# A change to a kernel

A Trainium2 kernel in raw Bass. Each change is traced through the code before it is run; then its result is given, and at the end why.

## The inputs

From the reference program:

~~~python
kernel_name = 'mk_adj_resnorm_d1_adj_r2_8797a3'
_drawn_inputs = setup_inputs
def setup_inputs(seed: int=0):
    np.random.seed(seed)
    _w = jnp.asarray
    def _rec_inputs():
        import jax
        import jax.numpy as jnp
        _gk = jax.random.key(seed)
        x = -0.0002928 + 1 * jax.random.normal(jax.random.fold_in(_gk, 1), (8, 1024, 128), jnp.float32)
        _w = (1.0 + jnp.arange(1024, dtype=jnp.float32)) ** (-0.5)
        _w = _w / _w.mean()
        _pij = jnp.clip(0.0078125 * _w[:, None] * _w[None, :], 0.0, 1.0)
        _a = jax.random.uniform(jax.random.fold_in(_gk, 2), (8, 1024, 1024)) < _pij
        _af = _a.astype(jnp.float32)
        adj = _af
        _nm = jnp.ones((8, 1024), dtype=bool)
        nodemask = jnp.where(_nm, 1.0, 0.0).astype(jnp.float32)
        return (x, adj, nodemask)
    x, adj, nodemask = _rec_inputs()
    def _L0_gnn_setup():
        import jax, jax.numpy as jnp
        import numpy as np
        B, N, C, L = (32, 512, 128, 4)
        def _gru_cell(m, h, w_ih, w_hh, b_ih, b_hh):
            gx = m @ w_ih.T + b_ih
            gh = h @ w_hh.T + b_hh
            xr, xz, xn = jnp.split(gx, 3, axis=-1)
            hr, hz, hn = jnp.split(gh, 3, axis=-1)
            r = jax.nn.sigmoid(xr + hr)
            z = jax.nn.sigmoid(xz + hz)
            n = jnp.tanh(xn + r * hn)
            return (1.0 - z) * n + z * h
        key = jax.random.key(seed)
        ks = jax.random.split(key, 8)
        x = jax.random.normal(ks[0], (B, N, C), dtype=jnp.float32)
        adj = jax.random.randint(ks[1], (B, N, N), 0, 2).astype(jnp.float32)
        mask = jnp.ones((B, N), dtype=jnp.float32)
        s = 1.0 / np.sqrt(C)
        weight = jax.random.uniform(ks[2], (L, C, C), minval=-s, maxval=s, dtype=jnp.float32)
        w_ih = jax.random.uniform(ks[3], (L, 3 * C, C), minval=-s, maxval=s, dtype=jnp.float32)
        w_hh = jax.random.uniform(ks[4], (L, 3 * C, C), minval=-s, maxval=s, dtype=jnp.float32)
        b_ih = jax.random.uniform(ks[5], (L, 3 * C), minval=-s, maxval=s, dtype=jnp.float32)
        b_hh = jax.random.uniform(ks[6], (L, 3 * C), minval=-s, maxval=s, dtype=jnp.float32)
        return {'x': x, 'adj': adj, 'mask': mask, 'weight': weight, 'w_ih': w_ih, 'w_hh': w_hh, 'b_ih': b_ih, 'b_hh': b_hh}
    _L0_gnn_all = _L0_gnn_setup()
    _L0_gnn_in = {k: v for k, v in _L0_gnn_all.items() if k in ('weight', 'w_ih', 'w_hh', 'b_ih', 'b_hh')}
    del _L0_gnn_all
    return {'x': x, 'adj': adj, 'nodemask': nodemask, 'L0_gnn_weight': _L0_gnn_in['weight'], 'L0_gnn_w_ih': _L0_gnn_in['w_ih'], 'L0_gnn_w_hh': _L0_gnn_in['w_hh'], 'L0_gnn_b_ih': _L0_gnn_in['b_ih'], 'L0_gnn_b_hh': _L0_gnn_in['b_hh']}
def setup_inputs(seed=0):
    import zlib
    import numpy as np
    out = dict(_drawn_inputs(seed))
    spreads = {}
    factors = {}
    for name, (base, spread) in spreads.items():
        noise = np.random.default_rng([zlib.crc32(name.encode()), seed]).standard_normal(out[name].shape)
        drawn = base * np.exp(spread * noise) if base else spread * noise
        out[name] = jnp.asarray(drawn.astype(out[name].dtype))
    for name, factor in factors.items():
        out[name] = (out[name] * factor).astype(out[name].dtype)
    return out
~~~

## The kernel

This version passes the check below. Parts that the changes do not touch are left out, as marked.

~~~python
from contextlib import ExitStack
import concourse.bass as bass
from concourse import mybir
F32 = mybir.dt.float32
F32R = mybir.dt.float32r
I32 = mybir.dt.int32
ALU = mybir.AluOpType
ACT = mybir.ActivationFunctionType
AX = mybir.AxisListType
P = 128
EPS = 1e-5
def gnn_kernel(nc, x, adj, nodemask, weight, w_ih, w_hh, b_ih, b_hh, out):
    B, N, C = x.shape
    L = weight.shape[0]
    NB = N // P
    H = N // 2
    HB = NB // 2
    G = 3
    PAIRS = B // 2
    STEPS = 2 * L
    HS = 2 * STEPS
    HS_IN = HS - 4
    LOWBITS = 0xFFF
    ctx = ExitStack()
    with ctx:
        def sb(name, shape, dt=F32):
            return ctx.enter_context(nc.sbuf_tensor(name, shape, dt))
        def sem(name):
            return ctx.enter_context(nc.semaphore(name))
        adj_hi = sb("adj_hi", [P, 2, NB, N], F32R)
        adj_in = sb("adj_in", [P, NB, N])
        x_in = sb("x_in", [P, 2, NB, C])
        y = sb("y", [P, 2, NB, C])
        nat_hi = sb("nat_hi", [P, 2, NB, C], F32R)
        nat_lo = sb("nat_lo", [P, 2, NB, C], F32R)
# ... lines 36 to 40 left out
        work = sb("work", [P, 4, 2, H])
        r_sb, z_sb, t_sb, n_sb = (work[:, i] for i in range(4))
        wx_hi = sb("wx_hi", [P, L, G * C], F32R)
        wx_lo = sb("wx_lo", [P, L, G * C], F32R)
        wh_hi = sb("wh_hi", [P, L, G * C], F32R)
        wh_lo = sb("wh_lo", [P, L, G * C], F32R)
        ident = sb("ident", [P, P])
        ones = sb("ones", [P, 1])
        act_scratch = sb("act_scratch", [P, 1])
        bias = sb("bias", [P, 2, L * G])
        bsum = sb("bsum", [P, L * G])
        mask = sb("mask", [P, B * NB])
# ... lines 53 to 60 left out
        p_S = [ctx.enter_context(nc.psum_tensor(f"p_S{h}", [P, H], F32)) for h in range(2)]
        p_r = ctx.enter_context(nc.psum_tensor("p_r", [P, H], F32))
        p_z = ctx.enter_context(nc.psum_tensor("p_z", [P, H], F32))
        p_hn = ctx.enter_context(nc.psum_tensor("p_hn", [P, H], F32))
        p_xn = ctx.enter_context(nc.psum_tensor("p_xn", [P, H], F32))
        p_tr = [ctx.enter_context(nc.psum_tensor(f"p_tr{h}", [P, HB, P], F32)) for h in range(2)]
        p_start = [(p_S[0], p_S[1], p_hn), (p_r, p_z, p_xn)]
        def flat(t):
            return t[:, :, :].rearrange("p a b -> p (a b)")
        places_start = [work[:, 0:2].rearrange("p a b c -> p (a b c)")[:, 0:N], hT[:, 1],
                        y[:, 0].rearrange("p a b -> p (a b)"), y[:, 1].rearrange("p a b -> p (a b)")]
        w_nat = [t[:, 0:(1 + 2 * G) * C].rearrange("p (q d) -> p q d", d=C) for t in places_start]
        w_tr = work[:, 2].rearrange("p a b -> p (a b)")[:, 0:2 * (1 + G) * C].rearrange("p (l d) -> p l d", l=2)
        bias_rows, mask_rows = (t[:, N - P:N] for t in places_start[0:2])
        ident_zero = sem("ident_zero")
        ident_made = sem("ident_made")
        rows_in = sem("rows_in")
# ... lines 78 to 80 left out
        start_joined = sem("start_joined")
        start_hi = sem("start_hi")
        start_lo = sem("start_lo")
        rows_tr = sem("rows_tr")
        rows_out = sem("rows_out")
        adj_loaded = [sem(f"adj_loaded{j}") for j in range(NB)]
        adj_ready = sem("adj_ready")
        adj_checked = sem("adj_checked")
        low_zero = sem("low_zero")
        ones_made = sem("ones_made")
        x_loaded = [sem(f"x_loaded{s}") for s in range(2)]
        y_loaded = [sem(f"y_loaded{s}") for s in range(2)]
        out_stored = [sem(f"out_stored{s}") for s in range(2)]
        xnat_hi = sem("xnat_hi")
        xnat_lo = sem("xnat_lo")
# ... lines 96 to 145 left out
        CHAIN = 5
# ... lines 147 to 149 left out
        out_v = out.rearrange("b (j p) c -> b p j c", p=P)
        def pairs(eng, body):
            body(0, True, False)
            with eng.Fori(1, PAIRS - 1) as p:
                body(p, False, False)
            body(PAIRS - 1, False, True)
        def general(eng, body, stores=False):
            eng.wait_ge(y_normed, B)
            eng.wait_ge(flag_made, 1)
            with eng.If(eng.value_load(flag[0:1, 0:1], min_val=0, max_val=1) != 0):
                with eng.Fori(0, B) as b:
                    body(b)
                if stores:
                    eng.wait_ge(out_stored[1], 16 * (PAIRS + B))
        def half(h):
            return slice(h * H, (h + 1) * H)
        block = ctx.enter_context(nc.Block())
        @block.sync
        def _(sp):
            def load_layer(l):
                sp.dma_start(w_nat[l][:, 0], weight[l]).then_inc(w_in[l], 16)
                sp.dma_start(w_nat[l][:, 1:1 + G], w_ih[l].rearrange("(q p) d -> p q d", p=P)).then_inc(w_in[l], 16)
                sp.dma_start(w_nat[l][:, 1 + G:], w_hh[l].rearrange("(q p) d -> p q d", p=P)).then_inc(w_in[l], 16)
            for l in range(L):
                load_layer(l)
            sp.dma_start(bias_rows[0:L * G], b_ih.rearrange("l (q p) -> (l q) p", p=P)).then_inc(rows_in, 16)
            sp.dma_start(bias_rows[L * G:2 * L * G], b_hh.rearrange("l (q p) -> (l q) p", p=P)).then_inc(rows_in, 16)
            sp.dma_start(mask_rows[0:B * NB], nodemask.rearrange("b (j p) -> (b j) p", p=P)).then_inc(rows_in, 16)
            sp.dma_start(x_in[:, 0], x_v[0]).then_inc(x_loaded[0], 16)
            for j in range(NB):
                sp.dma_start(adj_in[:, j], adj_v[0, j]).then_inc(adj_loaded[j], 16)
            sp.dma_start(x_in[:, 1], x_v[1]).then_inc(x_loaded[1], 16)
            for j in range(NB):
                sp.wait_ge(adj_ready, j + 1)
                sp.wait_ge(adj_checked, j + 1)
                sp.dma_start(adj_in[:, j], adj_v[1, j]).then_inc(adj_loaded[j], 16)
            def next_adj(p, s):
                for j in range(NB):
                    sp.wait_ge(adj_checked, NB * (2 * p + 1 + s) + j + 1)
                    sp.wait_ge(adj_ready, NB * (2 * p + 1 + s) + j + 1)
                    sp.dma_start(adj_in[:, j], adj_v[2 * p + 2 + s, j]).then_inc(adj_loaded[j], 16)
            def store(p, s):
                sp.wait_ge(y_normed, 2 * p + s + 1)
                sp.dma_start(out_v[2 * p + s], y[:, s]).then_inc(out_stored[s], 16)
            def body(p, first, last):
                if first:
                    sp.wait_ge(start_tr, L)
                else:
                    store(p - 1, 1)
                for s in range(2):
                    if not first:
                        sp.wait_ge(out_stored[s], 16 * p)
                    sp.dma_start(y[:, s], x_v[2 * p + s]).then_inc(y_loaded[s], 16)
                if not last:
                    next_adj(p, 0)
                    for s in range(2):
                        sp.wait_ge(x_tr, 4 * p + 2 * s + 2)
                        sp.wait_ge(xnat_lo, 2 * p + s + 1)
                        sp.dma_start(x_in[:, s], x_v[2 * p + 2 + s]).then_inc(x_loaded[s], 16)
                    next_adj(p, 1)
                store(p, 0)
            pairs(sp, body)
            store(PAIRS - 1, 1)
            for s in range(2):
                sp.wait_ge(out_stored[s], 16 * PAIRS)
            def graph(b):
                sp.dma_start(adj_in[:, :, :], adj_v[b].rearrange("j p n -> p j n")).then_inc(g_loaded, 16)
                sp.dma_start(x_in[:, 0], x_v[b]).then_inc(g_loaded, 16)
                sp.wait_ge(out_stored[1], 16 * PAIRS + 16 * b)
                sp.dma_start(y[:, 0], x_v[b]).then_inc(g_loaded, 16)
                sp.wait_ge(g_normed, b + 1)
                sp.dma_start(out_v[b], y[:, 0]).then_inc(out_stored[1], 16)
            general(sp, graph, stores=True)
        @block.tensor
        def _(pe):
            pe.wait_ge(ident_made, 1)
            def transpose_weights(l):
                pi, ph, pj = p_start[l % 2]
                pe.wait_ge(w_in[l], 48)
                if l >= 2:
                    pe.wait_ge(start_lo, l - 1)
                nc.tensor.transpose(pj[:, G * C:(G + 1) * C], w_nat[l][:, 0], ident[:, :])
                for q in range(G):
                    nc.tensor.transpose(pi[:, q * C:(q + 1) * C], w_nat[l][:, 1 + q], ident[:, :])
                for q in range(G):
                    last = nc.tensor.transpose(ph[:, q * C:(q + 1) * C], w_nat[l][:, 1 + G + q], ident[:, :])
                last.then_inc(start_tr, 1)
            def join_weights(l):
                pi, ph, pj = p_start[l % 2]
                pe.wait_ge(start_copied, l + 1)
                nc.tensor.matmul(pj[:, 0:G * C], w_tr[:, l % 2, 0:C], w_tr[:, l % 2, C:],
                                 start=True, stop=True).then_inc(start_joined, 1)
            transpose_weights(0)
            for l in range(L):
                if l + 1 < L:
                    transpose_weights(l + 1)
                join_weights(l)
            pe.wait_ge(start_lo, L)
            pe.wait_ge(rows_in, 48)
            nc.tensor.transpose(p_hn[:, 0:2 * L * G], bias_rows[0:2 * L * G], ident[0:2 * L * G, 0:2 * L * G])
            nc.tensor.transpose(p_xn[:, 0:B * NB], mask_rows[0:B * NB], ident[0:B * NB, 0:B * NB]).then_inc(rows_tr, 1)
            def transpose_x(p, s, first):
                pe.wait_ge(x_loaded[s], 16 * (p + 1))
                for h in range(2):
                    if not first:
                        pe.wait_ge(y_added, 4 * (p - 1) + 2 * s + h + 1)
                    elif s == 1:
                        pe.wait_ge(xT_done, h + 1)
                    for i in range(HB):
                        last = nc.tensor.transpose(p_tr[h][:, i, :], x_in[:, s, h * HB + i], ident[:, :])
                    last.then_inc(x_tr, 1)
            def transpose_h(p, g, h):
                pe.wait_ge(h_new, HS * p + 2 * g + h + 1)
                if g == STEPS - 1:
                    pass
                for i in range(HB):
                    n0 = h * H + i * P
                    last = nc.tensor.transpose(p_tr[h][:, i, :], hT[:, g % 2, n0:n0 + P], ident[:, :])
                last.then_inc(h_tr, 1)
            def aggregate(p, g, first):
                l, s = divmod(g, 2)
                if first and l == 0:
                    pe.wait_ge(xnat_lo, s + 1)
                    for j in range(NB):
                        pe.wait_ge(adj_ready, NB * s + j + 1)
                        for h in range(2):
                            nc.tensor.matmul(p_S[h][:, :], nat_hi[:, s, j], adj_hi[:, s, j, half(h)],
                                             start=(j == 0), stop=False)
                            last = nc.tensor.matmul(p_S[h][:, :], nat_lo[:, s, j], adj_hi[:, s, j, half(h)],
                                                    start=False, stop=(j == NB - 1))
                            if j == NB - 1:
                                last.then_inc(s_done, 1)
                    return
                if l == 0:
                    pe.wait_ge(xnat_lo, 2 * p + s + 1)
                else:
                    pe.wait_ge(nat_split, HS_IN * p + 2 * (g - 2) + 2)
                for h in range(2):
                    for j in range(NB):
                        if l == 0 and h == 0:
                            pe.wait_ge(adj_ready, NB * (2 * p + s) + j + 1)
                        for part in (nat_hi, nat_lo):
                            last = nc.tensor.matmul(p_S[h][:, :], part[:, s, j], adj_hi[:, s, j, half(h)],
                                                    start=(j == 0 and part is nat_hi),
                                                    stop=(j == NB - 1 and part is nat_lo))
                    last.then_inc(s_done, 1)
            def product(bank, w, l, q, v, start, stop):
                w_h, w_l = w
                v_h, v_l = v
                cols = slice(q * C, (q + 1) * C)
                nc.tensor.matmul(bank[:, :], w_h[:, l, cols], v_h, start=start, stop=False)
                nc.tensor.matmul(bank[:, :], w_h[:, l, cols], v_l, start=False, stop=False)
                return nc.tensor.matmul(bank[:, :], w_l[:, l, cols], v_h, start=False, stop=stop)
            def gates(p, g, h, first):
# ... lines 304 to 318 left out
                if prior:
                    pe.wait_ge(t_mul, HS * p + k)
                product(p_hn, (wh_hi, wh_lo), l, 2, state, True, True).then_inc(hn_done, 1)
                pe.wait_ge(s_split, HS * p + k + 1)
                product(p_r, (wx_hi, wx_lo), l, 0, fed, False, True).then_inc(r_done, 1)
                if prior:
                    pe.wait_ge(t_add, HS * p + k)
                product(p_xn, (wx_hi, wx_lo), l, 2, fed, True, True).then_inc(xn_done, 1)
                product(p_z, (wx_hi, wx_lo), l, 1, fed, False, True).then_inc(z_done, 1)
            def transpose_former(p, g, h, first):
                if g == 0:
                    if not first:
                        pe.wait_ge(xT_done, 4 * p + h + 1)
                        transpose_h(p - 1, STEPS - 1, h)
                else:
                    if g == 1:
                        pe.wait_ge(xT_done, 4 * p + 2 + h + 1)
                    else:
                        pe.wait_ge(nat_split, HS_IN * p + 2 * (g - 2) + h + 1)
                    transpose_h(p, g - 1, h)
            def body(p, first, last):
                for g in range(STEPS):
                    if g < 2:
                        transpose_x(p, g, first)
                    aggregate(p, g, first)
                    if g == 0 and first:
                        pe.wait_ge(rows_out, 2)
                    for h in range(2):
                        transpose_former(p, g, h, first)
                        gates(p, g, h, first)
            pairs(pe, body)
            pe.wait_ge(low_red, 1)
            pe.wait_ge(r_act, HS * PAIRS)
            nc.tensor.matmul(p_r[0:1, 0:1], lowf[:, 0:1], ones[:, 0:1], start=True, stop=True).then_inc(low_sum, 1)
            for h in range(2):
                pe.wait_ge(y_added, 4 * (PAIRS - 1) + h + 1)
# ... lines 355 to 393 left out
        def _(act):
            def copy(dst, src):
                return nc.scalar.activation(dst, src, ACT.Copy)
            act.wait_ge(ones_made, 1)
            nc.scalar.activation(act_scratch[:, :], ones[:, :], ACT.Sigmoid)
            def split_weights(l):
                pi, ph, pj = p_start[l % 2]
                act.wait_ge(start_tr, l + 1)
                copy(wh_hi[:, l], ph[:, 0:G * C])
                act.wait_ge(start_joined, l + 1)
                copy(wx_hi[:, l], pj[:, 0:G * C]).then_inc(start_hi, 1)
            for l in range(L):
                split_weights(l)
            def take_adj(p, s, j):
                act.wait_ge(adj_loaded[j], 16 * (2 * p + s + 1))
                copy(adj_hi[:, s, j], adj_in[:, j]).then_inc(adj_ready, 1)
            def split_x(p, s, first):
                act.wait_ge(x_loaded[s], 16 * (p + 1))
                if not first:
                    act.wait_ge(s_done, HS * (p - 1) + 2 * (STEPS - 2 + s) + 2)
                copy(nat_hi[:, s], x_in[:, s]).then_inc(xnat_hi, 1)
            def take_xT(p, s):
                for h in range(2):
                    act.wait_ge(x_tr, 4 * p + 2 * s + h + 1)
                    copy(hT[:, s, half(h)], flat(p_tr[h]))
                    copy(hT_hi[:, s, half(h)], flat(p_tr[h])).then_inc(xT_hi, 1)
            def take_former(p, g, h):
                act.wait_ge(h_tr, HS * p + 2 * g + h + 1)
                copy(nat_hi[:, g % 2, h * HB:(h + 1) * HB], p_tr[h][:, :, :]).then_inc(nat_hi_made, 1)
            def gate(dst, bank, done, made, func, b, p, k):
                act.wait_ge(done, HS * p + k + 1)
                nc.scalar.activation(dst, bank, func, bias=b).then_inc(made, 1)
            def s_high(p, g, h):
                act.wait_ge(s_done, HS * p + 2 * g + h + 1)
                copy(S_hi[:, h], p_S[h][:, :]).then_inc(s_hi_made, 1)
            def h_high(p, g, h):
                act.wait_ge(h_new, HS * p + 2 * g + h + 1)
                copy(hT_hi[:, g % 2, half(h)], hT[:, g % 2, half(h)]).then_inc(h_hi_made, 1)
            def body(p, first, last):
                for g in range(STEPS):
                    l, s = divmod(g, 2)
                    blocks = {0: ((p, 1), ((), (0, 1), (2, 3, 4), (5, 6, 7)) if first
                                  else ((), (3, 4), (5, 6), (7,))),
                              STEPS - 2: ((p + 1, 0), ((), (0,), (1,), (2, 3, 4))),
                              STEPS - 1: ((p + 1, 0), ((5,), (6,), (7,), ()))}
                    graph_of, places = blocks.get(g, (None, ((),) * 4))
                    if last and g:
                        places = ((),) * 4
                    def fill(n):
                        for j in places[n]:
                            take_adj(*graph_of, j)
                    if l == 0 and not (first and g == 0):
                        take_xT(p, s)
                    s_high(p, g, 0)
                    if 1 <= g <= STEPS - 2:
                        h_high(p, g - 1, 1)
                    if g == 0:
                        split_x(p, 1, first)
                    elif g == STEPS - 1 and not last:
                        split_x(p + 1, 0, False)
                    fill(0)
                    s_high(p, g, 1)
                    if 1 <= g <= STEPS - 2:
                        take_former(p, g - 1, 0)
                    fill(1)
                    for h in range(2):
                        k = 2 * g + h
                        gate(r_sb[:, h], p_r[:, :], r_done, r_act, ACT.Sigmoid, bsum[:, G * l:G * l + 1], p, k)
                        gate(z_sb[:, h], p_z[:, :], z_done, z_act, ACT.Sigmoid, bsum[:, G * l + 1:G * l + 2], p, k)
                        if h == 0 and 1 <= g <= STEPS - 2:
                            take_former(p, g - 1, 1)
                        gate(n_sb[:, h], t_sb[:, h], t_add, n_act, ACT.Tanh, bias[:, 0, G * l + 2:G * l + 3], p, k)
                        if h == 0:
                            fill(2)
                    if l < L - 1:
                        h_high(p, g, 0)
                    fill(3)
                    if g == STEPS - 1 and not last:
                        for j in range(3):
                            take_adj(p + 1, 1, j)
            split_x(0, 0, True)
            take_xT(0, 0)
            for j in range(NB):
                take_adj(0, 0, j)
            act.wait_ge(rows_out, 2)
            pairs(act, body)
            def graph(b):
                for h in range(2):
                    act.wait_ge(g_xtr, 2 * b + h + 1)
                    copy(hT[:, 0, half(h)], flat(p_tr[h])).then_inc(g_xT, 1)
                for l in range(L):
                    for h in range(2):
                        act.wait_ge(g_s, 2 * L * b + 2 * l + h + 1)
                        copy(g_S[:, half(h)], p_S[h][:, :]).then_inc(g_s_out, 1)
                    for h in range(2):
                        m = 2 * L * b + 2 * l + h
                        act.wait_ge(g_gates, m + 1)
                        nc.scalar.activation(r_sb[:, 0], p_r[:, :], ACT.Sigmoid, bias=bsum[:, G * l:G * l + 1])
                        nc.scalar.activation(z_sb[:, 0], p_z[:, :], ACT.Sigmoid,
                                             bias=bsum[:, G * l + 1:G * l + 2]).then_inc(g_rz, 1)
                        act.wait_ge(g_dve, CHAIN * m + 2)
                        nc.scalar.activation(n_sb[:, 0], t_sb[:, 0], ACT.Tanh,
                                             bias=bias[:, 0, G * l + 2:G * l + 3]).then_inc(g_n, 1)
            general(act, graph)
        @block.vector
        def _(dve):
            def lo(dst, src, hi):
                return nc.vector.tensor_tensor(dst, src, hi.bitcast(F32), ALU.subtract)
            nc.vector.memset(ones[:, :], 1.0).then_inc(ones_made, 1)
            nc.vector.memset(low[:, :], 0).then_inc(low_zero, 1)
            dve.wait_ge(low_zero, 1)
            def copy_weights(l):
                pi, ph, pj = p_start[l % 2]
                dve.wait_ge(start_tr, l + 1)
                if l >= 2:
                    dve.wait_ge(start_joined, l - 1)
                nc.vector.tensor_copy(w_tr[:, l % 2, 0:C], pj[:, G * C:(G + 1) * C])
                nc.vector.tensor_copy(w_tr[:, l % 2, C:], pi[:, 0:G * C]).then_inc(start_copied, 1)
            copy_weights(0)
            for l in range(L):
                pi, ph, pj = p_start[l % 2]
                if l == 0:
                    copy_weights(1)
                dve.wait_ge(start_hi, l + 1)
                lo(wh_lo[:, l], ph[:, 0:G * C], wh_hi[:, l])
                lo(wx_lo[:, l], pj[:, 0:G * C], wx_hi[:, l]).then_inc(start_lo, 1)
                if l + 2 < L:
                    copy_weights(l + 2)
            dve.wait_ge(rows_tr, 1)
            nc.vector.tensor_copy(bias[:, :, :].rearrange("p a b -> p (a b)"), p_hn[:, 0:2 * L * G]).then_inc(rows_out, 1)
            nc.vector.tensor_copy(mask[:, :], p_xn[:, 0:B * NB])
            dve.wait_ge(rows_out, 1)
            nc.vector.tensor_tensor(bsum[:, :], bias[:, 0], bias[:, 1], ALU.add).then_inc(rows_out, 1)
            def check_adj(p, s, j, first=False):
                dve.wait_ge(adj_loaded[j], 16 * (2 * p + s + 1))
                if not (first and s == 0 and j == 0):
                    dve.wait_ge(adj_checked, NB * (2 * p + s) + j)
                nc.vector.tensor_tensor(low[:, :], low[:, :], adj_in[:, j].bitcast(I32),
                                        ALU.bitwise_or).then_inc(adj_checked, 1)
            def split_x(p, s):
                dve.wait_ge(xnat_hi, 2 * p + s + 1)
                lo(nat_lo[:, s], x_in[:, s], nat_hi[:, s]).then_inc(xnat_lo, 1)
            def take_xT(p, s):
                for h in range(2):
                    dve.wait_ge(xT_hi, 4 * p + 2 * s + h + 1)
                    lo(hT_lo[:, s, half(h)], flat(p_tr[h]), hT_hi[:, s, half(h)]).then_inc(xT_done, 1)
            def take_former(p, g, h):
                dve.wait_ge(nat_hi_made, HS_IN * p + 2 * g + h + 1)
                lo(nat_lo[:, g % 2, h * HB:(h + 1) * HB], p_tr[h][:, :, :],
                   nat_hi[:, g % 2, h * HB:(h + 1) * HB]).then_inc(nat_split, 1)
            def residual(p, s, h):
                if h == 0:
                    dve.wait_ge(y_loaded[s], 16 * (p + 1))
                dve.wait_ge(h_tr, HS * p + 2 * (STEPS - 2 + s) + h + 1)
                for i in range(HB):
                    j = h * HB + i
# ... lines 550 to 558 left out
            def wait_stats(p, s, h):
                dve.wait_ge(y_stats, 4 * p + 2 * s + h + 1)
            def moments(s, h):
                for j in range(h * HB, (h + 1) * HB):
                    last = nc.vector.bn_aggr(mv[:, s, j], stats[:, j])
                if h == 1:
                    last.then_inc(y_aggr, 1)
            def variance_eps(p, s):
                dve.wait_ge(y_aggr, 2 * p + s + 1)
                nc.vector.tensor_scalar(vare[:, s], mv[:, s, :, 1], EPS, None, ALU.add).then_inc(var_eps, 1)
            def normalise(p, s):
                dve.wait_ge(rstd_made, 2 * p + s + 1)
                for j in range(NB):
                    last = nc.vector.tensor_scalar(y[:, s, j], y[:, s, j], mv[:, s, j, 0:1], rstd[:, s, j:j + 1],
                                                   ALU.subtract, ALU.mult)
                last.then_inc(y_normed, 1)
            def s_low(p, g, h):
                dve.wait_ge(s_hi_made, HS * p + 2 * g + h + 1)
                lo(S_lo[:, h], p_S[h][:, :], S_hi[:, h]).then_inc(s_split, 1)
            def new_state(p, g, h):
                dve.wait_ge(d_mul, HS * p + 2 * g + h + 1)
                nc.vector.tensor_tensor(hT[:, g % 2, half(h)], n_sb[:, h], t_sb[:, h], ALU.add).then_inc(h_new, 1)
            def h_low(p, g, h):
                dve.wait_ge(h_hi_made, HS_IN * p + 2 * g + h + 1)
                lo(hT_lo[:, g % 2, half(h)], hT[:, g % 2, half(h)], hT_hi[:, g % 2, half(h)]).then_inc(h_split, 1)
            def mask_low():
                dve.wait_ge(adj_checked, B * NB)
                nc.vector.tensor_scalar(low[:, :], low[:, :], LOWBITS, None, ALU.bitwise_and).then_inc(low_masked, 1)
                dve.wait_ge(low_masked, 1)
                nc.vector.tensor_reduce(lowf[:, :], low[:, :], AX.X, ALU.max).then_inc(low_red, 1)
            def body(p, first, last):
                checks = [(p, 1, j) for j in range(NB)] + [(p + 1, 0, j) for j in range(NB) if not last]
                def fill(g):
                    if g and checks:
                        check_adj(*checks.pop(0))
                for g in range(STEPS):
                    l, s = divmod(g, 2)
                    ended = (p, 0) if g == STEPS - 1 else (p - 1, 1) if g == 0 and not first else None
                    if g:
                        new_state(p, g - 1, 1)
                    elif not first:
                        new_state(p - 1, STEPS - 1, 1)
                    if l == 0 and not (first and g == 0):
                        take_xT(p, s)
                    s_low(p, g, 0)
                    if g < 2 and not first:
                        normalise(p - 1, g)
                    if 1 <= g <= STEPS - 2:
                        h_low(p, g - 1, 1)
                    if g == 0:
                        split_x(p, 1)
                    elif g == STEPS - 1 and not last:
                        split_x(p + 1, 0)
                    fill(g)
                    s_low(p, g, 1)
                    for h in range(2):
                        k = 2 * g + h
                        if h == 0:
                            if ended:
                                residual(*ended, 0)
                                wait_stats(*ended, 0)
                            elif g:
                                take_former(p, g - 1, 0)
                        dve.wait_ge(hn_done, HS * p + k + 1)
                        dve.wait_ge(r_act, HS * p + k + 1)
                        nc.vector.scalar_tensor_tensor(t_sb[:, h], p_hn[:, :], bias[:, 1, G * l + 2:G * l + 3],
                                                       r_sb[:, h], ALU.add, ALU.mult).then_inc(t_mul, 1)
                        if ended:
                            moments(ended[1], h)
                        dve.wait_ge(xn_done, HS * p + k + 1)
                        dve.wait_ge(t_mul, HS * p + k + 1)
                        nc.vector.tensor_tensor(t_sb[:, h], p_xn[:, :], t_sb[:, h], ALU.add).then_inc(t_add, 1)
                        if h == 0:
                            if ended:
                                residual(*ended, 1)
                                wait_stats(*ended, 1)
                            elif g:
                                take_former(p, g - 1, 1)
                            fill(g)
                    if ended:
                        variance_eps(*ended)
                    new_state(p, g, 0)
                    if l < L - 1:
                        h_low(p, g, 0)
                    fill(g)
                    if last and g == STEPS // 2:
                        mask_low()
            split_x(0, 0)
            take_xT(0, 0)
            for j in range(NB):
                check_adj(0, 0, j, True)
            pairs(dve, body)
            new_state(PAIRS - 1, STEPS - 1, 1)
            dve.wait_ge(low_sum, 1)
            nc.vector.tensor_scalar(flag[0:1, :], p_r[0:1, 0:1], 0.0, None, ALU.is_gt).then_inc(flag_made, 1)
            for h in range(2):
                residual(PAIRS - 1, 1, h)
# ... lines 656 to 660 left out
            def graph(b):
                for l in range(L):
                    for h in range(2):
# ... lines 664 to 668 left out
                        dve.wait_ge(g_dve, CHAIN * m + 1)
                        nc.vector.tensor_tensor(t, p_xn[:, :], t, ALU.add).then_inc(g_dve, 1)
                        dve.wait_ge(g_n, m + 1)
                        nc.vector.tensor_tensor(t, hT[:, 0, half(h)], n, ALU.subtract).then_inc(g_dve, 1)
# ... lines 673 to 677 left out
                    for h in range(2):
                        if l < L - 1:
                            last = nc.vector.tensor_copy(x_in[:, 0, h * HB:(h + 1) * HB], p_tr[h][:, :, :])
                        if l == L - 1:
                            for i in range(HB):
                                j = h * HB + i
                                last = nc.vector.scalar_tensor_tensor(
                                    y[:, 0, j], p_tr[h][:, i, :], mask[:, bass.ds(NB * b + j, 1)], y[:, 0, j],
                                    ALU.mult, ALU.add)
                    last.then_inc(g_nat if l < L - 1 else g_added, 1)
                dve.wait_ge(g_added, b + 1)
                for j in range(NB):
# ... lines 690 to 705 left out
        def _(pool):
            nc.gpsimd.memset(ident[:, :], 0.0).then_inc(ident_zero, 1)
            pool.wait_ge(ident_zero, 1)
            nc.gpsimd.affine_select(out=ident[:, :], in_=ident[:, :], compare_op=ALU.not_equal, fill=1.0,
                                    base=0, pattern=[[-1, P]], channel_multiplier=1).then_inc(ident_made, 1)
            nc.gpsimd.memset(mhalf[:, :], -0.5)
            def inverse_deviation(p, s):
                pool.wait_ge(var_eps, 2 * p + s + 1)
                nc.gpsimd.tensor_tensor(rstd[:, s], vare[:, s], mhalf[:, :], ALU.pow).then_inc(rstd_made, 1)
            def body(p, first, last):
                for g in range(STEPS):
                    l, s = divmod(g, 2)
                    for h in range(2):
                        k = 2 * g + h
                        pool.wait_ge(n_act, HS * p + k + 1)
                        nc.gpsimd.tensor_tensor(t_sb[:, h], hT[:, s, half(h)], n_sb[:, h],
                                                ALU.subtract).then_inc(d_sub, 1)
                        pool.wait_ge(d_sub, HS * p + k + 1)
                        nc.gpsimd.tensor_tensor(t_sb[:, h], z_sb[:, h], t_sb[:, h],
                                                ALU.mult).then_inc(d_mul, 1)
                    if g == 0 and not first:
                        inverse_deviation(p - 1, 1)
                    elif g == STEPS - 1:
                        inverse_deviation(p, 0)
            pairs(pool, body)
            inverse_deviation(PAIRS - 1, 1)
            def graph(b):
                pool.wait_ge(g_var, b + 1)
                nc.gpsimd.tensor_tensor(rstd[:, 0], vare[:, 0], mhalf[:, :], ALU.pow).then_inc(g_rstd, 1)
            general(pool, graph)
_INS = ['x', 'adj', 'nodemask', 'L0_gnn_weight', 'L0_gnn_w_ih', 'L0_gnn_w_hh', 'L0_gnn_b_ih', 'L0_gnn_b_hh']
def kernel(**inputs):
# ... lines 738 to 743 left out
    for name in _INS:
        a = _np.ascontiguousarray(inputs[name])
        arrays[f"in_{name}_dram"] = a
        args.append(nc.dram_tensor(f"in_{name}_dram", a.shape, _mybir.dt.from_np(a.dtype), kind="ExternalInput").ap())
    out = nc.dram_tensor("out_0_dram", inputs["x"].shape, _mybir.dt.float32, kind="ExternalOutput").ap()
# ... lines 749 to 752 left out
~~~

## The check

Each version is built for the chip and then run in the instruction-level simulator with its race detector on. The run must end, and the outputs must be finite and agree with the reference within bounds. A version can fail by a data race, a semaphore race, a deadlock, NaN or inf, wrong values, a read of memory that it has not written, or a refusal by the build. The simulator fills memory that was never written with NaN and refuses most reads of bytes that still belong to an earlier tile. The race detector takes semaphore waits and drains, with what follows from them, as order. Queue order serves between TensorE's matmuls and transposes, except in the row-tile case below; on another engine it does not order a compute instruction's write after an earlier compute instruction's read, whatever the distance. It also counts as data races, when nothing orders them, two engines on one PSUM bank and 32-partition quadrant, reads included; two matmuls from different row tiles of one tiling mode into one bank and quadrant; and two Pool instructions in which different Q7 cores both read or both write the same 16 partitions, the cores being counted from each operand's start partition. A wait on an engine's compute instruction covers its earlier compute instructions. Most reads of SBUF or PSUM bytes last written under another tensor's name are refused, padding included.

## Change 1, to the kernel above

~~~diff
--- before.py
+++ after.py
@@ -64,13 +64,14 @@
         p_hn = ctx.enter_context(nc.psum_tensor("p_hn", [P, H], F32))
         p_xn = ctx.enter_context(nc.psum_tensor("p_xn", [P, H], F32))
         p_tr = [ctx.enter_context(nc.psum_tensor(f"p_tr{h}", [P, HB, P], F32)) for h in range(2)]
-        p_start = [(p_S[0], p_S[1], p_hn), (p_r, p_z, p_xn)]
+        p_start = [(p_r, p_z), (p_S[0], p_S[1]), (p_hn, p_xn), (p_r, p_z)]
+        p_rows = p_start[L - 1][1][:, G * C:]
         def flat(t):
             return t[:, :, :].rearrange("p a b -> p (a b)")
         places_start = [work[:, 0:2].rearrange("p a b c -> p (a b c)")[:, 0:N], hT[:, 1],
                         y[:, 0].rearrange("p a b -> p (a b)"), y[:, 1].rearrange("p a b -> p (a b)")]
         w_nat = [t[:, 0:(1 + 2 * G) * C].rearrange("p (q d) -> p q d", d=C) for t in places_start]
-        w_tr = work[:, 2].rearrange("p a b -> p (a b)")[:, 0:2 * (1 + G) * C].rearrange("p (l d) -> p l d", l=2)
+        w_tr = work[:, 2:4].rearrange("p a b c -> p (a b c)")[:, 0:L * (1 + G) * C].rearrange("p (l d) -> p l d", l=L)
         bias_rows, mask_rows = (t[:, N - P:N] for t in places_start[0:2])
         ident_zero = sem("ident_zero")
         ident_made = sem("ident_made")
@@ -81,11 +82,11 @@
         start_joined = sem("start_joined")
         start_hi = sem("start_hi")
         start_lo = sem("start_lo")
-        rows_tr = sem("rows_tr")
         rows_out = sem("rows_out")
         adj_loaded = [sem(f"adj_loaded{j}") for j in range(NB)]
         adj_ready = sem("adj_ready")
         adj_checked = sem("adj_checked")
+        adj1_ready = sem("adj1_ready")
         low_zero = sem("low_zero")
         ones_made = sem("ones_made")
         x_loaded = [sem(f"x_loaded{s}") for s in range(2)]
@@ -163,6 +164,16 @@
                     eng.wait_ge(out_stored[1], 16 * (PAIRS + B))
         def half(h):
             return slice(h * H, (h + 1) * H)
+        def wait_adj(eng, p, s, j, first):
+            if first and s == 1:
+                if j % 2:
+                    eng.wait_ge(adj1_ready, j // 2 + 1)
+                else:
+                    eng.wait_ge(adj_ready, NB + j // 2 + 1)
+            elif first:
+                eng.wait_ge(adj_ready, j + 1)
+            else:
+                eng.wait_ge(adj_ready, NB * (2 * p + s) - NB // 2 + j + 1)
         block = ctx.enter_context(nc.Block())
         @block.sync
         def _(sp):
@@ -180,13 +191,16 @@
                 sp.dma_start(adj_in[:, j], adj_v[0, j]).then_inc(adj_loaded[j], 16)
             sp.dma_start(x_in[:, 1], x_v[1]).then_inc(x_loaded[1], 16)
             for j in range(NB):
-                sp.wait_ge(adj_ready, j + 1)
+                wait_adj(sp, 0, 0, j, True)
                 sp.wait_ge(adj_checked, j + 1)
                 sp.dma_start(adj_in[:, j], adj_v[1, j]).then_inc(adj_loaded[j], 16)
-            def next_adj(p, s):
+            def next_adj(p, s, first):
                 for j in range(NB):
                     sp.wait_ge(adj_checked, NB * (2 * p + 1 + s) + j + 1)
-                    sp.wait_ge(adj_ready, NB * (2 * p + 1 + s) + j + 1)
+                    if s == 0:
+                        wait_adj(sp, p, 1, j, first)
+                    else:
+                        wait_adj(sp, p + 1, 0, j, False)
                     sp.dma_start(adj_in[:, j], adj_v[2 * p + 2 + s, j]).then_inc(adj_loaded[j], 16)
             def store(p, s):
                 sp.wait_ge(y_normed, 2 * p + s + 1)
@@ -201,12 +215,12 @@
                         sp.wait_ge(out_stored[s], 16 * p)
                     sp.dma_start(y[:, s], x_v[2 * p + s]).then_inc(y_loaded[s], 16)
                 if not last:
-                    next_adj(p, 0)
+                    next_adj(p, 0, first)
                     for s in range(2):
                         sp.wait_ge(x_tr, 4 * p + 2 * s + 2)
                         sp.wait_ge(xnat_lo, 2 * p + s + 1)
                         sp.dma_start(x_in[:, s], x_v[2 * p + 2 + s]).then_inc(x_loaded[s], 16)
-                    next_adj(p, 1)
+                    next_adj(p, 1, first)
                 store(p, 0)
             pairs(sp, body)
             store(PAIRS - 1, 1)
@@ -224,30 +238,26 @@
         def _(pe):
             pe.wait_ge(ident_made, 1)
             def transpose_weights(l):
-                pi, ph, pj = p_start[l % 2]
+                px, ph = p_start[l]
                 pe.wait_ge(w_in[l], 48)
-                if l >= 2:
-                    pe.wait_ge(start_lo, l - 1)
-                nc.tensor.transpose(pj[:, G * C:(G + 1) * C], w_nat[l][:, 0], ident[:, :])
+                if l == L - 1:
+                    pe.wait_ge(start_lo, 1)
                 for q in range(G):
-                    nc.tensor.transpose(pi[:, q * C:(q + 1) * C], w_nat[l][:, 1 + q], ident[:, :])
+                    nc.tensor.transpose(px[:, q * C:(q + 1) * C], w_nat[l][:, 1 + q], ident[:, :])
+                nc.tensor.transpose(px[:, G * C:(G + 1) * C], w_nat[l][:, 0], ident[:, :])
+                if l == L - 1:
+                    pe.wait_ge(rows_in, 48)
+                    nc.tensor.transpose(p_rows[:, 0:2 * L * G], bias_rows[0:2 * L * G],
+                                        ident[0:2 * L * G, 0:2 * L * G])
+                    nc.tensor.transpose(p_rows[:, 2 * L * G:2 * L * G + B * NB], mask_rows[0:B * NB],
+                                        ident[0:B * NB, 0:B * NB])
                 for q in range(G):
                     last = nc.tensor.transpose(ph[:, q * C:(q + 1) * C], w_nat[l][:, 1 + G + q], ident[:, :])
                 last.then_inc(start_tr, 1)
             def join_weights(l):
-                pi, ph, pj = p_start[l % 2]
                 pe.wait_ge(start_copied, l + 1)
-                nc.tensor.matmul(pj[:, 0:G * C], w_tr[:, l % 2, 0:C], w_tr[:, l % 2, C:],
+                nc.tensor.matmul(p_start[l][0][:, 0:G * C], w_tr[:, l, G * C:], w_tr[:, l, 0:G * C],
                                  start=True, stop=True).then_inc(start_joined, 1)
-            transpose_weights(0)
-            for l in range(L):
-                if l + 1 < L:
-                    transpose_weights(l + 1)
-                join_weights(l)
-            pe.wait_ge(start_lo, L)
-            pe.wait_ge(rows_in, 48)
-            nc.tensor.transpose(p_hn[:, 0:2 * L * G], bias_rows[0:2 * L * G], ident[0:2 * L * G, 0:2 * L * G])
-            nc.tensor.transpose(p_xn[:, 0:B * NB], mask_rows[0:B * NB], ident[0:B * NB, 0:B * NB]).then_inc(rows_tr, 1)
             def transpose_x(p, s, first):
                 pe.wait_ge(x_loaded[s], 16 * (p + 1))
                 for h in range(2):
@@ -258,10 +268,18 @@
                     for i in range(HB):
                         last = nc.tensor.transpose(p_tr[h][:, i, :], x_in[:, s, h * HB + i], ident[:, :])
                     last.then_inc(x_tr, 1)
+            transpose_weights(0)
+            transpose_weights(1)
+            join_weights(0)
+            transpose_weights(2)
+            join_weights(1)
+            transpose_weights(3)
+            join_weights(2)
+            transpose_x(0, 0, True)
+            join_weights(3)
+            pe.wait_ge(start_lo, 2)
             def transpose_h(p, g, h):
                 pe.wait_ge(h_new, HS * p + 2 * g + h + 1)
-                if g == STEPS - 1:
-                    pass
                 for i in range(HB):
                     n0 = h * H + i * P
                     last = nc.tensor.transpose(p_tr[h][:, i, :], hT[:, g % 2, n0:n0 + P], ident[:, :])
@@ -271,7 +289,7 @@
                 if first and l == 0:
                     pe.wait_ge(xnat_lo, s + 1)
                     for j in range(NB):
-                        pe.wait_ge(adj_ready, NB * s + j + 1)
+                        wait_adj(pe, p, s, j, True)
                         for h in range(2):
                             nc.tensor.matmul(p_S[h][:, :], nat_hi[:, s, j], adj_hi[:, s, j, half(h)],
                                              start=(j == 0), stop=False)
@@ -287,7 +305,7 @@
                 for h in range(2):
                     for j in range(NB):
                         if l == 0 and h == 0:
-                            pe.wait_ge(adj_ready, NB * (2 * p + s) + j + 1)
+                            wait_adj(pe, p, s, j, False)
                         for part in (nat_hi, nat_lo):
                             last = nc.tensor.matmul(p_S[h][:, :], part[:, s, j], adj_hi[:, s, j, half(h)],
                                                     start=(j == 0 and part is nat_hi),
@@ -338,10 +356,11 @@
                     transpose_h(p, g - 1, h)
             def body(p, first, last):
                 for g in range(STEPS):
-                    if g < 2:
+                    if g < 2 and not (first and g == 0):
                         transpose_x(p, g, first)
                     aggregate(p, g, first)
                     if g == 0 and first:
+                        pe.wait_ge(start_lo, L)
                         pe.wait_ge(rows_out, 2)
                     for h in range(2):
                         transpose_former(p, g, h, first)
@@ -396,14 +415,14 @@
                 return nc.scalar.activation(dst, src, ACT.Copy)
             act.wait_ge(ones_made, 1)
             nc.scalar.activation(act_scratch[:, :], ones[:, :], ACT.Sigmoid)
-            def split_weights(l):
-                pi, ph, pj = p_start[l % 2]
+            def split_w_hh(l):
                 act.wait_ge(start_tr, l + 1)
-                copy(wh_hi[:, l], ph[:, 0:G * C])
+                if l == L - 1:
+                    act.wait_ge(rows_out, 1)
+                copy(wh_hi[:, l], p_start[l][1][:, 0:G * C])
+            def split_joined(l):
                 act.wait_ge(start_joined, l + 1)
-                copy(wx_hi[:, l], pj[:, 0:G * C]).then_inc(start_hi, 1)
-            for l in range(L):
-                split_weights(l)
+                copy(wx_hi[:, l], p_start[l][0][:, 0:G * C]).then_inc(start_hi, 1)
             def take_adj(p, s, j):
                 act.wait_ge(adj_loaded[j], 16 * (2 * p + s + 1))
                 copy(adj_hi[:, s, j], adj_in[:, j]).then_inc(adj_ready, 1)
@@ -432,7 +451,7 @@
             def body(p, first, last):
                 for g in range(STEPS):
                     l, s = divmod(g, 2)
-                    blocks = {0: ((p, 1), ((), (0, 1), (2, 3, 4), (5, 6, 7)) if first
+                    blocks = {0: ((p, 1), ((), (0,), (2, 4), (6,)) if first
                                   else ((), (3, 4), (5, 6), (7,))),
                               STEPS - 2: ((p + 1, 0), ((), (0,), (1,), (2, 3, 4))),
                               STEPS - 1: ((p + 1, 0), ((5,), (6,), (7,), ()))}
@@ -471,9 +490,19 @@
                     if g == STEPS - 1 and not last:
                         for j in range(3):
                             take_adj(p + 1, 1, j)
+            split_w_hh(0)
+            split_w_hh(1)
+            split_joined(0)
+            split_w_hh(2)
+            split_joined(1)
             split_x(0, 0, True)
-            take_xT(0, 0)
-            for j in range(NB):
+            split_joined(2)
+            split_w_hh(3)
+            take_adj(0, 0, 0)
+            split_joined(3)
+            for j in range(1, NB):
+                if j == NB - 2:
+                    take_xT(0, 0)
                 take_adj(0, 0, j)
             act.wait_ge(rows_out, 2)
             pairs(act, body)
@@ -503,25 +532,25 @@
             nc.vector.memset(low[:, :], 0).then_inc(low_zero, 1)
             dve.wait_ge(low_zero, 1)
             def copy_weights(l):
-                pi, ph, pj = p_start[l % 2]
                 dve.wait_ge(start_tr, l + 1)
-                if l >= 2:
-                    dve.wait_ge(start_joined, l - 1)
-                nc.vector.tensor_copy(w_tr[:, l % 2, 0:C], pj[:, G * C:(G + 1) * C])
-                nc.vector.tensor_copy(w_tr[:, l % 2, C:], pi[:, 0:G * C]).then_inc(start_copied, 1)
-            copy_weights(0)
-            for l in range(L):
-                pi, ph, pj = p_start[l % 2]
-                if l == 0:
-                    copy_weights(1)
+                nc.vector.tensor_copy(w_tr[:, l], p_start[l][0][:, 0:(1 + G) * C]).then_inc(start_copied, 1)
+            def split_weights(l):
                 dve.wait_ge(start_hi, l + 1)
-                lo(wh_lo[:, l], ph[:, 0:G * C], wh_hi[:, l])
-                lo(wx_lo[:, l], pj[:, 0:G * C], wx_hi[:, l]).then_inc(start_lo, 1)
-                if l + 2 < L:
-                    copy_weights(l + 2)
-            dve.wait_ge(rows_tr, 1)
-            nc.vector.tensor_copy(bias[:, :, :].rearrange("p a b -> p (a b)"), p_hn[:, 0:2 * L * G]).then_inc(rows_out, 1)
-            nc.vector.tensor_copy(mask[:, :], p_xn[:, 0:B * NB])
+                lo(wh_lo[:, l], p_start[l][1][:, 0:G * C], wh_hi[:, l])
+                lo(wx_lo[:, l], p_start[l][0][:, 0:G * C], wx_hi[:, l]).then_inc(start_lo, 1)
+            def split_x(p, s):
+                dve.wait_ge(xnat_hi, 2 * p + s + 1)
+                lo(nat_lo[:, s], x_in[:, s], nat_hi[:, s]).then_inc(xnat_lo, 1)
+            for l in range(L - 1):
+                copy_weights(l)
+            split_weights(0)
+            split_weights(1)
+            copy_weights(3)
+            nc.vector.tensor_copy(bias[:, :, :].rearrange("p a b -> p (a b)"), p_rows[:, 0:2 * L * G])
+            nc.vector.tensor_copy(mask[:, :], p_rows[:, 2 * L * G:2 * L * G + B * NB]).then_inc(rows_out, 1)
+            split_weights(2)
+            split_x(0, 0)
+            split_weights(3)
             dve.wait_ge(rows_out, 1)
             nc.vector.tensor_tensor(bsum[:, :], bias[:, 0], bias[:, 1], ALU.add).then_inc(rows_out, 1)
             def check_adj(p, s, j, first=False):
@@ -530,13 +559,13 @@
                     dve.wait_ge(adj_checked, NB * (2 * p + s) + j)
                 nc.vector.tensor_tensor(low[:, :], low[:, :], adj_in[:, j].bitcast(I32),
                                         ALU.bitwise_or).then_inc(adj_checked, 1)
-            def split_x(p, s):
-                dve.wait_ge(xnat_hi, 2 * p + s + 1)
-                lo(nat_lo[:, s], x_in[:, s], nat_hi[:, s]).then_inc(xnat_lo, 1)
             def take_xT(p, s):
                 for h in range(2):
                     dve.wait_ge(xT_hi, 4 * p + 2 * s + h + 1)
                     lo(hT_lo[:, s, half(h)], flat(p_tr[h]), hT_hi[:, s, half(h)]).then_inc(xT_done, 1)
+            def take_adj1(j):
+                dve.wait_ge(adj_loaded[j], 32)
+                nc.vector.tensor_copy(adj_hi[:, 1, j], adj_in[:, j]).then_inc(adj1_ready, 1)
             def take_former(p, g, h):
                 dve.wait_ge(nat_hi_made, HS_IN * p + 2 * g + h + 1)
                 lo(nat_lo[:, g % 2, h * HB:(h + 1) * HB], p_tr[h][:, :, :],
@@ -588,21 +617,23 @@
                 nc.vector.tensor_reduce(lowf[:, :], low[:, :], AX.X, ALU.max).then_inc(low_red, 1)
             def body(p, first, last):
                 checks = [(p, 1, j) for j in range(NB)] + [(p + 1, 0, j) for j in range(NB) if not last]
+                if first:
+                    checks = [(0, 0, NB - 2), (0, 0, NB - 1)] + checks
                 def fill(g):
-                    if g and checks:
+                    if checks and (g or (first and checks[0][1] == 0)):
                         check_adj(*checks.pop(0))
                 for g in range(STEPS):
                     l, s = divmod(g, 2)
                     ended = (p, 0) if g == STEPS - 1 else (p - 1, 1) if g == 0 and not first else None
                     if g:
                         new_state(p, g - 1, 1)
+                        if first and g == 1:
+                            take_adj1(7)
                     elif not first:
                         new_state(p - 1, STEPS - 1, 1)
                     if l == 0 and not (first and g == 0):
                         take_xT(p, s)
                     s_low(p, g, 0)
-                    if g < 2 and not first:
-                        normalise(p - 1, g)
                     if 1 <= g <= STEPS - 2:
                         h_low(p, g - 1, 1)
                     if g == 0:
@@ -611,6 +642,8 @@
                         split_x(p + 1, 0)
                     fill(g)
                     s_low(p, g, 1)
+                    if g < 2 and not first:
+                        normalise(p - 1, g)
                     for h in range(2):
                         k = 2 * g + h
                         if h == 0:
@@ -635,18 +668,23 @@
                             elif g:
                                 take_former(p, g - 1, 1)
                             fill(g)
+                            if first and g == 0:
+                                take_adj1(1)
+                    if first and g == 0:
+                        take_adj1(3)
                     if ended:
                         variance_eps(*ended)
                     new_state(p, g, 0)
                     if l < L - 1:
                         h_low(p, g, 0)
+                    if first and g == 0:
+                        take_adj1(5)
                     fill(g)
                     if last and g == STEPS // 2:
                         mask_low()
-            split_x(0, 0)
+            for j in range(NB - 2):
+                check_adj(0, 0, j, True)
             take_xT(0, 0)
-            for j in range(NB):
-                check_adj(0, 0, j, True)
             pairs(dve, body)
             new_state(PAIRS - 1, STEPS - 1, 1)
             dve.wait_ge(low_sum, 1)
~~~

### Trace

1. Diff by hunk.
- `p_start` becomes four (px, ph) bank pairs; `p_rows` is `p_z[:, 384:512]`; `w_tr` widens to `work[:, 2:4]`, one slot per layer.
- `rows_tr` goes; `adj1_ready` comes.
- New `wait_adj` carries the shifted `adj_ready` counts; SP uses it in the startup loop and in `next_adj`.
- PE: weight transposes, bias/mask transposes and joins are reordered; `transpose_x(0, 0, True)` moves ahead of the body; `start_lo` is waited for 2, then L.
- ACT: `split_weights` splits into `split_w_hh` and `split_joined`; startup is interleaved; odd blocks of graph 1 leave ACT.
- DVE: startup reordered; `take_adj1` copies the odd blocks; checks (0,0,6) and (0,0,7) move into the body; `normalise` moves after `s_low(p, g, 1)`.

2. Shapes. B=8, N=1024, L=4, NB=8, H=512, PAIRS=4, STEPS=8. `w_tr` needs 4·4·128 = 2048 columns; `work[:, 2:4]` gives 2·2·512 = 2048. `p_rows` needs 24 + 64 = 88 of 128 columns. `places_start[0]` is the first 1024 columns of `work[:, 0:2]`, disjoint from `w_tr`. The join has `w_tr[:, l, G*C:]` (transposed weight) as lhsT and columns 0:384 (transposed w_ih) as rhs. The copy takes `p_start[l][0][:, 0:512]` in that layout, so the product is unchanged.

3. Do start-up banks collide? Layers 0, 1, 2 have (p_r,p_z), (p_S0,p_S1), (p_hn,p_xn). `join_weights(l)` writes px after `start_copied` l+1, so DVE has left it. ACT reads ph after `start_tr` l+1, and px only after `start_joined` l+1. DVE's `split_weights(l)` waits `start_hi` l+1, which follows both ACT reads. Thus ACT and DVE never share a bank for layers 0 to 2.

4. Layer 3 reuses p_r and p_z. PE waits `start_lo` 1, which follows DVE's reads of both, itself behind `start_hi` 1 and so behind ACT's reads. After `start_tr` 4 DVE reads p_r, then p_z through `p_rows`; ACT could read p_z at that moment. `act.wait_ge(rows_out, 1)` stands before that copy, and the increment is on the mask copy, the last `p_rows` read. `join_weights(3)` writes p_r after `start_copied` 4.

5. Three kinds of transpose now write p_z: contraction 24 (bias), 64 (mask) and 128 (w_hh). Are these different row tiles in one bank? All operands start at partition 0, so no two sit at different row positions of one tiling mode, and the columns are disjoint (384:408, 408:472, 0:384). By the Trainium skill's PSUM page, `first_mm` clears bits and keeps data, so earlier columns stay readable. The mixture of tile heights in the `p_z` bank is new and is a residual risk, but nothing printed makes them distinct tiles of one mode.

6. Start-up cycle, each queue by hand. PE: tr 0, tr 1, join 0 (copied 1), tr 2, join 1 (copied 2), tr 3 (`start_lo` 1). DVE: copies 0, 1, 2 need `start_tr` 3, already issued; split 0 needs `start_hi` 1 from ACT, which needs tr 2 and join 0. So `start_lo` 1 arrives. DVE split 1 needs `start_hi` 2: ACT needs `start_tr` 3 and join 1, both available. Then copy 3 takes `start_tr` 4 and `rows_out` becomes 1. ACT: `split_x(0,0)`, joined 2 (join 2 after tr 3, copied 3), w_hh 3, block 0, joined 3 (join 3, copied 4). DVE split 2, `split_x(0,0)`, split 3 follow. `rows_in` and x loads are issued by SP with no wait. The chain ends.

7. Start-up to body. PE waits `start_lo` 2 before the p_S matmuls: layer 1's readers are finished. Before `gates` it waits `start_lo` 4 and `rows_out` 2, freeing p_r, p_z, p_hn, p_xn and making all weight parts and biases ready. `bias` and `mask` are both covered on DVE by `dve.wait_ge(rows_out, 1)`, since the mask copy carries that increment. The moved p_tr write meets fresh banks; `transpose_x(0,1)` waits `xT_done`. `t_sb` and `n_sb`, which alias `w_tr`, are first rewritten behind `hn_done` and `t_add`, after PE's joins. `r_sb` and `hT[:, 1]`, holding the rows, are rewritten behind `r_done` and `x_tr` 3, after tr 3. y loads wait `start_tr` 4.

8. `adj_ready` counts. Graph 0 brings 8. ACT takes graph 1 in order 0, 2, 4, 6: values 9, 10, 11, 12; `NB + j // 2 + 1` gives 9, 10, 11, 12. DVE takes 1, 3, 5, 7: `adj1_ready` 1 to 4, and `j // 2 + 1` gives the same. Graph 2, j=0: 16 − 4 + 1 = 13, the next increment. Graph 5 (p=2, s=1), j=3: 40 − 4 + 4 = 40, which matches 12 + 3·8 + 4. Last, graph 7, j=7: 56 − 4 + 8 = 60 = 64 − 4. Each semaphore has one incrementing engine.

9. Overwrites of `adj_in`. For graph 2 SP waits `adj_checked` 8 + j + 1 and, by parity, ACT's or DVE's copy. So the `adj_loaded[j]` wait for 32 cannot be overtaken by 48. `adj_hi[:, 1, j]` from DVE is read by PE behind `adj1_ready`; ACT's later overwrite at g=7 follows PE's `s_done`. The copy is fp32 SBUF into an fp32r tile, as `lo` already writes; adjacency values are 0 and 1, so no rounding arises.

10. Checks. Start-up does 0 to 5. At first g=0 the first `fill` has (0,0,6) and waits 6, the second has (0,0,7) and waits 7; the third sees s=1 and does nothing. From g=1 there are 21 places for 16 checks, so all run. The last pair's 8 finish by g=3, before `mask_low` at g=4 waits 64.

11. Does moving those checks block SP and so the body? Check 6 needs `s_low(0,0,0)` and `split_x(0,1)`, fed by graph 0 and by x_in[:, 1], which SP issued before its loop. ACT block 0 of graph 1 needs `adj_checked` 1; blocks 2, 4 need 5 at most; block 6 needs 7, given by the first fill. `take_adj1(1)`, (3), (5) need at most 6; (7) needs 8, given in g=0, and stands before `s_low(0,1,0)`, which depends on it through PE. Between them, ACT's tail `h_high(0,0,0)` waits `h_new` 1, issued after `take_adj1(3)`. No cycle.

12. Moved `normalise(p-1, g)`. SP's `store(p-1, 0)` waits for it, so its new predecessors must not wait on that store. `s_low(p,0,1)` and `s_low(p,1,1)` need graphs 2p and 2p+1; SP issues both in `next_adj` ahead of the store. Pool's `inverse_deviation(p-1,1)` runs after g=0, before g=1's `normalise`. `moments` still follows in the g=0 case; later reuse of `mv[:, s]` is reached through `y_normed`, the store, the reload and `y_loaded`, as read from `store` and `body`. Lines inside `residual`, `gates` and the general path are partly left out and are not judged.

13. Weighing. No order is found missing, counts agree on all pairs, and both start-up and first-pair queues advance. The riskiest new access is `p_rows` in the p_z bank shared with w_hh of layer 3; `act.wait_ge(rows_out, 1)` closes the engine conflict, and the common start partition answers the row-tile question. The forecast is that the version will pass.

Verdict before the run: it passes the check (chance of passing: 86 in 100).

### Result

The version passed the check.

## Why change 1 passed

A near version failed with a data race:

~~~text
PsumBankConflict: PSUM bank conflict (core 0): Activation READ(p_z) and the earlier DVE READ(p_z) both use PSUM bank 3, partitions 0-31, and nothing orders them: the earlier instruction is DVE instruction #12 and engine Activation is only synchronized with DVE instructions through #7.
Prior Instruction I-4208 : DVE TensorCopy out=[dt.float32@mask_set:[[64, 128], [1, 64]]] in=[dt.float32@p_z_set+408:[[512, 128], [1, 64]]] 
Current Instruction I-3300 : ACT Activation wait:S[start_tr]>=4 out=[dt.float32r@wh_hi_set+1152:[[1536, 128], [1, 384]]] in=[dt.float32@p_z_set:[[512, 128], [1, 384]], 0, 1, 0] func=ActivationFunctionType.Copy 
~~~

From that version to this one:

~~~diff
--- before.py
+++ after.py
@@ -418,4 +418,6 @@
             def split_w_hh(l):
                 act.wait_ge(start_tr, l + 1)
+                if l == L - 1:
+                    act.wait_ge(rows_out, 1)
                 copy(wh_hi[:, l], p_start[l][1][:, 0:G * C])
             def split_joined(l):
@@ -545,6 +547,6 @@
             split_weights(1)
             copy_weights(3)
-            nc.vector.tensor_copy(bias[:, :, :].rearrange("p a b -> p (a b)"), p_rows[:, 0:2 * L * G]).then_inc(rows_out, 1)
-            nc.vector.tensor_copy(mask[:, :], p_rows[:, 2 * L * G:2 * L * G + B * NB])
+            nc.vector.tensor_copy(bias[:, :, :].rearrange("p a b -> p (a b)"), p_rows[:, 0:2 * L * G])
+            nc.vector.tensor_copy(mask[:, :], p_rows[:, 2 * L * G:2 * L * G + B * NB]).then_inc(rows_out, 1)
             split_weights(2)
             split_x(0, 0)
~~~

The tight place is bank `p_z` at start-up. It holds layer 3's transposed w_hh in columns 0 to 383 and, through `p_rows`, the bias and mask rows from column 384. DVE empties `p_rows` while ACT reads the weights with `copy(wh_hi[:, l], p_start[l][1][:, 0:G * C])`. Both become free to run at `start_tr` 4, and disjoint columns do not help: the check counts two engines on one PSUM bank and 32-partition quadrant as a race, reads included, and the Trainium skill's PSUM page says the same of the chip, where such reads raise an error.

Two lines together order the pair. ACT has `act.wait_ge(rows_out, 1)` before layer 3's copy, and `.then_inc(rows_out, 1)` sits on the mask copy, the last read of `p_rows`; a wait on it also covers the bias copy before it.

The near version lacked the wait and had the increment on the bias copy. Its message names exactly the pair: DVE TensorCopy from `p_z_set+408`, 64 columns wide (the mask, as 2·4·3 = 24 and 384 + 24 = 408), against the ACT Activation from `p_z_set` waiting only `S[start_tr]>=4`. The wait alone, with the increment left on the bias copy, would still leave the mask copy unordered (not run).

The trace in hindsight. The forecast was right. Step 4 decided it: it named the ACT read of `p_z` against DVE's `p_rows` reads, and noted that the increment is on the mask copy.

Step 11 stands when recounted: graph 1's block 6 is loaded after `adj_checked` 6 + 1 = 7, which check 6, in the first `fill`, gives. Step 6 has one slip in a label: by its own numbering, `start_hi` 1 needs tr 1 (`start_tr` 2) and join 0, not tr 2, since ACT runs `split_joined(0)` before `split_w_hh(2)`; the chain still ends.

Step 5 left mixed transposes in one bank as a doubt; the pass settles it for the checker only. Step 12 left the unprinted lines of `residual` unjudged.

To carry over. When a change packs a second set of data into spare columns of a PSUM bank that two engines read, check that waits or drains, with what follows from them, order the two engines' reads, and, where a wait on a compute instruction of the engine that reads first does it, as here, that its increment is on the last of the reads that have to come before the wait, or on a later compute instruction of that engine.
